# A change to a kernel

A Trainium2 kernel in raw Bass. Each change is traced through the code before it is run; then its result is given, and at the end why.

## The inputs

From the reference program:

~~~python
kernel_name = 'mk_gnn_resnorm_d4_gnn_r32_8ccc69'
~~~

The reference program's inputs, by name, type and shape:

~~~text
x: float32 [2048, 512]
src: int32 [32768]
dst: int32 [32768]
edge_attr_4: float32 [32768, 4]
edge_attr_64: float32 [32768, 64]
edge_attr_8: float32 [32768, 8]
edge_weight: float32 [32768]
L0_gnn_weight: float32 [512, 512]
L1_gnn_W_e: float32 [64, 512]
L1_gnn_b_e: float32 [512]
L1_gnn_W1: float32 [512, 1024]
L1_gnn_b1: float32 [1024]
L1_gnn_g1: float32 [1024]
L1_gnn_beta1: float32 [1024]
L1_gnn_W2: float32 [1024, 512]
L1_gnn_b2: float32 [512]
L1_gnn_g2: float32 [512]
L1_gnn_beta2: float32 [512]
L1_gnn_eps: float32 []
L2_gnn_W_up0: float32 [128, 128]
L2_gnn_W_up1: float32 [128, 128]
L2_gnn_W_mlp1: float32 [8, 64]
L2_gnn_W_mlp2: float32 [64, 64]
L2_gnn_W_mlp3: float32 [64, 64]
L2_gnn_W_mlp4: float32 [64, 512]
L2_gnn_W_out0: float32 [256, 128]
L2_gnn_W_out1: float32 [256, 128]
L3_gnn_W_self: float32 [512, 512]
L3_gnn_W_neigh: float32 [512, 512]
L3_gnn_bias: float32 [512]
L3_gnn_gamma: float32 [512]
L3_gnn_beta: float32 [512]
~~~

## The kernel

This version passes the check below. Parts that the changes do not touch are left out, as marked.

~~~python
from contextlib import ExitStack
import concourse.bass as bass
from concourse import mybir
F32 = mybir.dt.float32
I32 = mybir.dt.int32
F32R = mybir.dt.float32r
ALU = mybir.AluOpType
ACT = mybir.ActivationFunctionType
AX = mybir.AxisListType
P = 128
N = 2048
D = 512
E = 32768
NT = N // P
# ... lines 15 to 17 left out
ST = NG * GROUP // P
U = 16
H8 = 8
PADS = ST - ET
TURNS = ST // U
ETURNS = ET // U
G_ALL = 16 * ST // H8
EA, EF, NY = 64, 8, 4
SMALL = 16
C_EF, C_Y, C_SRC, C_LOC = 0, EF, EF + NY, EF + NY + 1
# ... lines 28 to 32 left out
def wait(eng, sem, value):
    if isinstance(value, int) and value <= 0:
        return
    eng.wait_ge(sem, value)
# ... lines 37 to 41 left out
def ahead(turn, k, per, end):
    turn_k = turn + k // per if k // per else turn
    if isinstance(turn_k, int) and turn_k >= end:
        return None
    return turn_k, k % per, turn * per + k
# ... lines 47 to 51 left out
        self.eng, self.sem, self.n = eng, sem, 0
# ... lines 53 to 56 left out
def build(nc, a):
    ctx = ExitStack()
    with ctx:
        def sb(name, shape, dt=F32, at=ctx):
            return at.enter_context(nc.sbuf_tensor(name, shape, dt))
        sems = {}
        def sem(name):
            if name not in sems:
                sems[name] = ctx.enter_context(nc.semaphore(name))
            return sems[name]
        def gate(eng):
            eng.sem_inc(sem("gates"), 1)
        slots_d = nc.dram_tensor("slots_by_dst", [P * ST, ROW], F32, kind="Internal").ap()
        table = [nc.dram_tensor(f"nodes_{k}", [N, D], F32, kind="Internal").ap() for k in (1, 2, 3)]
        proj0 = nc.dram_tensor("projected_0", [N, D], F32, kind="Internal").ap()
        slots_d_v = slots_d.rearrange("(p t) c -> p t c", p=P)
        x_res = sb("x_res", [P, NT, D])
        acc = sb("acc", [P, NT * 2 * D])
        small = sb("small", [P, ST, SMALL])
        gath = [sb(f"gath{k}", [P, D]) for k in range(H8)]
        wbuf = sb("wbuf", [P, 8192])
        we_hi = sb("we_hi", [P, D], F32R)
        we_lo = sb("we_lo", [P, D], F32R)
        be = sb("be", [P, D])
        wup = sb("wup", [P, 2, P])
        ident = sb("ident", [P, P])
        iota = sb("iota", [P, ST])
# ... lines 84 to 93 stand in the diff
        deg = sb("deg", [P, NT])
        eps1 = sb("eps1", [P, 1])
        bn_in = sb("bn_in", [P, 36])
        bank = [ctx.enter_context(nc.psum_tensor(f"bank{k}", [P, 512], F32)) for k in range(8)]
        edge_small = acc[:, 12288:16384].rearrange("p (t c) -> p t c", c=SMALL)
        is_bin = acc[:, 0:4096].rearrange("p (b t) -> p b t", b=NT)
        count = acc[:, 4096:8192].rearrange("p (b t) -> p b t", b=NT)
        slots0 = acc[:, 8192:8192 + 4 * ST].rearrange("p (t c) -> p t c", c=4)
        pad_in = acc[:, 11264:11264 + PADS * NT].rearrange("p (t b) -> p t b", b=NT)
        acc_n = acc[:, 0:NT * D].rearrange("p (n d) -> p n d", d=D)
        s0 = ExitStack()
# ... lines 105 to 126 left out
        before = sb("before", [P, NT], F32, s0)
# ... lines 128 to 141 left out
        dense0 = small_flat[:, 0:6 * D].rearrange("p (b d) -> p b d", b=6)
        oh0 = small_flat[:, 6 * D:6 * D + H8 * P].rearrange("p (k n) -> p k n", k=H8)
# ... lines 144 to 147 left out
        s1 = ExitStack()
# ... lines 149 to 151 left out
        msg = [sb(f"msg{k}", [P, D], F32, s1) for k in range(4)]
        oh1 = sb("oh1", [P, H8, P], F32, s1)
        s1.close()
        s1d = ExitStack()
# ... lines 156 to 165 left out
        s1d.close()
        aT = acc[:, :].rearrange("p (f n) -> p f n", f=8)
        s2 = ExitStack()
        slot2 = sb("slot2", [P, 2, H8, SMALL], F32, s2)
        ef_in2 = sb("ef_in2", [P, H8, SMALL], F32, s2)
        efT = sb("efT", [P, P], F32, s2)
        hid = [wbuf[:, 2048 + D * k:2048 + D * (k + 1)] for k in range(2)]
        last = [wbuf[:, 3072 + D * e:3072 + D * (e + 1)] for e in range(2)]
# ... lines 174 to 176 left out
        oh2 = sb("oh2", [P, H8, P], F32, s2)
        scaled = [sb(f"scaled{k}", [P, 4, P], F32, s2) for k in range(4)]
        s2.close()
        s2d = ExitStack()
        dn = [sb(f"dn{k}", [P, 8, P], F32, s2d) for k in range(2)]
        dnT = [sb(f"dnT{k}", [P, 8, P], F32, s2d) for k in range(2)]
        dz = [sb(f"dz{k}", [P, D], F32, s2d) for k in range(2)]
        dy = [sb(f"dy{k}", [P, D], F32, s2d) for k in range(2)]
        s2d.close()
        s3 = ExitStack()
        slot3 = sb("slot3", [P, 2, H8, SMALL], F32, s3)
        oh3 = sb("oh3", [P, H8, P], F32, s3)
        s3.close()
        iota_b = iota[:, 0:NT]
        b1, g1, be1 = (bn_in[:, 8 * k:8 * k + 8] for k in range(3))
        b2, g2, be2 = (bn_in[:, 24 + 4 * k:28 + 4 * k] for k in range(3))
        w0 = wbuf[:, 0:2048].rearrange("p (k n) -> p k n", k=4)
        w1 = wbuf[:, 0:4096].rearrange("p (k n) -> p k n", k=4)
        w2 = wbuf[:, 4096:8192].rearrange("p (k n) -> p k n", k=8)
        we_f = wbuf[:, 2048:2560]
        m1 = wbuf[:, 0:512].rearrange("p (j n) -> p j n", j=4)
        m2 = wbuf[:, 512:640]
        m3 = wbuf[:, 640:896].rearrange("p (e n) -> p e n", e=2)
        m4 = wbuf[:, 896:1408]
# ... lines 201 to 206 stand in the diff
        block = ctx.enter_context(nc.Block())
        @block.sync
        def _(sp):
            def load(dst, src, name):
                sp.dma_start(dst, src).then_inc(sem(name), 16)
# ... lines 212 to 216 left out
            load(x_res[:, :, :], a["x"].rearrange("(n p) d -> p n d", p=P), "s_x")
# ... lines 218 to 226 left out
            def stage_dst(i):
                for h in range(2):
                    t0 = i * U + h * H8
                    wait(sp, sem(f"s_scat_d{h}"), i * (16 * H8))
                    gate(sp)
# ... lines 232 to 266 left out
            def up(i):
                for s in range(2):
# ... lines 269 to 271 left out
                    sp.dma_start(table[1][bass.ds(n * P, P), :], gath[s][:, :]).then_inc(sem(f"L1_st{s}"), 16)
            turns(sp, NT // 2, up)
            def nodes3(i):
                for s in range(2):
                    n = i * 2 + s
                    sp.wait_ge(sem("L2_x"), n + 1)
                    gate(sp)
                    sp.dma_start(table[2][bass.ds(n * P, P), :], x_res[:, bass.ds(n, 1), :]).then_inc(sem("L2_st"), 16)
            turns(sp, NT // 2, nodes3)
            sp.wait_ge(sem("L2_mm"), NT)
# ... lines 282 to 284 left out
            def store(i):
                for s in range(2):
                    n = i * 2 + s
                    sp.wait_ge(sem("L3_y"), n + 1)
                    gate(sp)
                    sp.dma_start(a["out"][bass.ds(n * P, P), :], dy[s][:, :]).then_inc(sem(f"L3_st{s}"), 16)
            turns(sp, NT // 2, store)
            for s in range(2):
                sp.wait_ge(sem(f"L3_st{s}"), 16 * (NT // 2))
        @block.gpsimd
        def _(pool):
# ... lines 296 to 299 left out
            pool.memset(pad_d[:, EA + C_LOC:EA + C_LOC + 1], -1.0).then_inc(sem("s_pad"), 1)
            pool.memset(edge_small[:, :, :], 0.0).then_inc(sem("s_pad"), 1)
            pool.memset(ident[:, :], 0.0).then_inc(sem("s_id"), 1)
# ... lines 303 to 305 left out
            pool.memset(eps_ln[:, :], LN_EPS).then_inc(sem("s_ones"), 1)
# ... lines 307 to 319 left out
            def gather(L, source, ready, total, free):
                def body(i):
                    for j in range(U):
                        h, k = divmod(j, H8)
                        T = i * U + j
                        pool.wait_ge(sem(f"L{L}_idx"), i * 2 + h + 1)
                        wait(pool, sem(f"L{L}_{free}"), T - H8 + 1)
                        gate(pool)
                        pool.wait_ge(sem(ready), total)
                        pool.indirect_dma_start(gath[k][:, :], None, source,
                                                bass.IndirectOffsetOnAxis(ap=idx[:, h, k:k + 1], axis=0))\
                            .then_inc(sem(f"gath{k}"), 16)
# ... lines 332 to 344 left out
            pool.memset(acc[:, :], 0.0).then_inc(sem("s_az"), 1)
            pool.wait_ge(sem("L1_st0"), 16 * (NT // 2))
            gather(2, table[1], "L1_st1", 16 * (NT // 2), "prod")
            pool.wait_ge(sem("L2_hs"), NT)
            pool.memset(acc[:, 0:NT * D], 0.0).then_inc(sem("s_az"), 1)
            gather(3, table[2], "L2_st", 16 * NT, "seg")
        @block.scalar
        def _(act):
            act.wait_ge(sem("s_attr"), 32)
            act.wait_ge(sem("s_pad"), 2)
            nc.scalar.activation(edge_small[:, :, C_EF:C_EF + EF], ef_in, ACT.Copy).then_inc(sem("s_small"), 1)
            nc.scalar.activation(edge_small[:, :, C_Y:C_Y + NY], y_in, ACT.Copy).then_inc(sem("s_small"), 1)
            act.wait_ge(sem("s_key0"), 16)
            nc.scalar.activation(edge_small[:, :, C_SRC], key[0][:, :], ACT.Copy).then_inc(sem("s_small"), 1)
            act.wait_ge(sem("s_key1"), 16)
            nc.scalar.activation(dst_f[:, :], key[1][:, :], ACT.Copy).then_inc(sem("s_vals"), 1)
            act.wait_ge(sem("s_w"), 16)
            nc.scalar.activation(w_hi[:, :], w_in[:, :], ACT.Copy).then_inc(sem("s_vals"), 1)
            act.wait_ge(sem("s_small"), 3)
            act.wait_ge(sem("s_x"), 16)
            def copy0(i, ss):
                at_n = ahead(i, ss, 2, NT // 2)
                if at_n is None:
                    return
                _, s, n = at_n
                wait(act, sem("L0_tr"), n - 1)
                nc.scalar.activation(dense0[:, s, :], x_res[:, bass.ds(n, 1), :], ACT.Copy).then_inc(sem("L0_hs"), 1)
            def turned0(i, ss):
                at_n = ahead(i, ss, 2, NT // 2)
                if at_n is None:
                    return
                _, s, n = at_n
                act.wait_ge(sem("L0_tr"), n + 1)
                wait(act, sem("L0_mm"), n - 1)
                nc.scalar.activation(dense0[:, 2 + s, :], bank[6 + s][:, :], ACT.Copy).then_inc(sem("L0_hT"), 1)
# ... lines 380 to 382 left out
            def project0(i):
                for s in range(2):
# ... lines 385 to 389 left out
                    nc.scalar.activation(dense0[:, 4 + s, :], bank[4 + s][:, :], ACT.Copy).then_inc(sem("L0_pr"), 1)
                    act.wait_ge(sem("L0_pr"), n + 1)
                    act.dma_start(proj0[bass.ds(n * P, P), :], dense0[:, 4 + s, :]).then_inc(sem(f"L0_pst{s}"), 16)
# ... lines 393 to 405 left out
            def idx0(i):
                for h in range(2):
# ... lines 408 to 411 left out
                    nc.scalar.activation(idx[:, h], slots0[:, bass.ds(H * H8, H8), 0], ACT.Copy).then_inc(sem("L0_idx"), 1)
            turns(act, TURNS, idx0)
            def root(L, n, s):
                act.wait_ge(sem(f"L{L}_mv"), n + 1)
                nc.scalar.activation(std[:, s:s + 1], mv[:, s, 1:2], ACT.Sqrt, bias=eps_ln[:, :]).then_inc(sem(f"L{L}_std"), 1)
            def nodes0(i):
                for s in range(2):
# ... lines 419 to 421 left out
                    act.dma_start(table[0][bass.ds(n * P, P), :], dense0[:, 2 + s, :]).then_inc(sem(f"L0_st{s}"), 16)
            turns(act, NT // 2, nodes0)
            def small1(i, hh):
# ... lines 425 to 431 left out
                nc.scalar.activation(idx[:, h], chunk[:, h, :, EA + C_SRC], ACT.Copy).then_inc(sem("L1_idx"), 1)
            def turned1(i, qq):
# ... lines 434 to 439 left out
                nc.scalar.activation(rowT[q][:, :], bank[6 + q % 2][:, :], ACT.Copy).then_inc(sem("L1_rowT"), 1)
# ... lines 441 to 448 left out
            def high1(i, hh):
# ... lines 450 to 455 left out
                nc.scalar.activation(parts[h][:, :, 0:EA], chunk[:, h, :, 0:EA], ACT.Copy).then_inc(sem("L1_high"), 1)
# ... lines 457 to 475 left out
            def turned1n(i):
                for s in range(2):
                    n = i * 2 + s
                    act.wait_ge(sem("L1_ntr"), n + 1)
                    nc.scalar.activation(hT[:, :, bass.ds(n * P, P)],
                                         bank[s][:, :].rearrange("p (k n) -> p k n", k=4), ACT.Copy).then_inc(sem("L1_hT"), 1)
            turns(act, NT // 2, turned1n)
            def evac1(c):
                for f in range(8):
                    F = c * 8 + f
                    act.wait_ge(sem("L1_h1"), F + 1)
                    nc.scalar.activation(aT[:, f, bass.ds(c * 512, 512)], bank[2 + f % 4][:, :], ACT.Identity,
                                         bias=b1[:, f:f + 1]).then_inc(sem("L1_ev1"), 1)
            turns(act, 4, evac1)
            act.wait_ge(sem("L1_bmv"), 1)
            nc.scalar.activation(bstd[:, :], bmv[:, :, 1], ACT.Sqrt, bias=eps_ln[:, :]).then_inc(sem("L1_bstd"), 1)
            act.wait_ge(sem("L1_bn"), 1)
            def silu1(c):
                if isinstance(c, int) and c >= 4:
                    return
                for f in range(8):
                    at = aT[:, f, bass.ds(c * 512, 512)]
# ... lines 498 to 500 left out
            def second1(c):
                silu1(c + 1)
                for g in range(4):
                    act.wait_ge(sem("L1_h2"), c * 4 + g + 1)
                    nc.scalar.activation(hT[:, g, bass.ds(c * 512, 512)], bank[2 + g][:, :], ACT.Identity,
                                         bias=b2[:, g:g + 1]).then_inc(sem("L1_ev2"), 1)
            turns(act, 4, second1)
            act.wait_ge(sem("L1_bmv"), 2)
            nc.scalar.activation(bstd[:, 0:4], bmv[:, 0:4, 1], ACT.Sqrt, bias=eps_ln[:, :]).then_inc(sem("L1_bstd"), 1)
            act.wait_ge(sem("L1_bn"), 2)
            def act1(i):
                for s in range(2):
                    n = i * 2 + s
                    wait(act, sem("L1_btr"), n - 1)
                    for g in range(4):
                        ins = nc.scalar.activation(gath[2 + s][:, P * g:P * g + P], hT[:, g, bass.ds(n * P, P)], ACT.Silu,
                                                   bias=bshift[:, g:g + 1], scale=bscale[:, g:g + 1])
# ... lines 518 to 520 left out
            nc.scalar.activation(nstd[:, :], nmv[:, :, 1], ACT.Sqrt, bias=eps_ln[:, :]).then_inc(sem("L1_std"), 1)
            def keep1(i, ss):
                at_n = ahead(i, ss, 2, NT // 2)
                if at_n is None:
                    return
                _, s, n = at_n
                act.wait_ge(sem("L1_xn"), n + 1)
                nc.scalar.activation(x_res[:, bass.ds(n, 1), :], gath[4 + s][:, :], ACT.Copy).then_inc(sem("L1_x"), 1)
                act.wait_ge(sem("L1_utr"), n + 1)
                wait(act, sem("L1_umm"), n - 1)
                nc.scalar.activation(gath[6 + s][:, :], bank[2 + s][:, :], ACT.Copy).then_inc(sem("L1_uT"), 1)
            keep1(0, 0)
            def up1(i):
                for s in range(2):
# ... lines 535 to 538 left out
                    nc.scalar.activation(gath[s][:, :], bank[4 + s][:, :], ACT.Copy, scale=P ** -0.5).then_inc(sem("L1_ub"), 1)
            turns(act, NT // 2, up1)
            def slots2(i, hh):
# ... lines 542 to 548 left out
                nc.scalar.activation(idx[:, h], small[:, bass.ds(H * H8, H8), C_SRC], ACT.Copy).then_inc(sem("L2_idx"), 1)
            def attributes2(i, hh):
# ... lines 551 to 556 left out
                nc.scalar.activation(ef_in2[:, :, :], small[:, bass.ds(H * H8, H8), :], ACT.Copy).then_inc(sem("L2_ef"), 1)
            def turned2(i, hh):
# ... lines 559 to 564 left out
                nc.scalar.activation(efT[:, :], bank[7][:, 0:P], ACT.Copy).then_inc(sem("L2_efT"), 1)
            def hidden2(i, hh, k):
# ... lines 567 to 575 left out
                for e in range(2):
                    nc.scalar.activation(last[e], bank[6 + e][:, :], ACT.Silu, scale=C2).then_inc(sem("L2_h"), 1)
                wait(act, sem("L2_w"), (H - 1) * H8)
                wait(act, sem("L2_h"), H * 4 + 4)
                for e in range(2):
                    nc.scalar.activation(last_parts[h][e][:, :], last[e], ACT.Copy).then_inc(sem("L2_high"), 1)
            def scaled2(i, jj):
# ... lines 583 to 588 left out
                act.wait_ge(sem(f"gath{k}"), 2 * G_ALL + turn * 32 + 16 * h + 16)
                wait(act, sem("L2_prod"), T - 1)
                nc.scalar.activation(dot[j % 2][:, :], gath[k][:, P:2 * P], ACT.Copy, scale=y[:, 1:2]).then_inc(sem("L2_dot"), 1)
                act.wait_ge(sem("L2_oh"), T + 1)
                wait(act, sem("L2_seg"), T - 3)
                for m in range(4):
                    nc.scalar.activation(scaled[j % 4][:, m, :], oh2[:, k, :], ACT.Copy, scale=y[:, m:m + 1])\
# ... lines 596 to 616 left out
            turns(act, TURNS, edges2)
            def copy2(i, ss):
                at_n = ahead(i, ss, 2, NT // 2)
                if at_n is None:
                    return
                _, s, n = at_n
# ... lines 623 to 654 stand in the diff
                if at_n is None:
                    return
# ... lines 657 to 674 stand in the diff
            pe.wait_ge(sem("s_id"), 4)
            pe.wait_ge(sem("s_ones"), 4)
            def counts(k):
                pe.wait_ge(sem("s_rcount"), k + 1)
                nc.tensor.matmul(bank[0][:, 0:NT], tri[:, :], rcount[:, :], start=True, stop=True)
                nc.tensor.matmul(bank[1][:, 0:NT], ones[:, :], rcount[:, :], start=True, stop=True).then_inc(sem("s_counts"), 1)
            counts(0)
            def turn0(i, ss):
                at_n = ahead(i, ss, 2, NT // 2)
                if at_n is None:
                    return
                _, s, n = at_n
                pe.wait_ge(sem("L0_hs"), n + 1)
                wait(pe, sem("L0_hT"), n - 1)
                for k in range(4):
                    ins = nc.tensor.transpose(bank[6 + s][:, P * k:P * k + P], dense0[:, s, P * k:P * k + P], ident[:, :])
# ... lines 691 to 693 left out
            def nodes0(i):
                for s in range(2):
# ... lines 696 to 699 left out
                    for k in range(4):
                        ins = nc.tensor.matmul(bank[4 + s][:, :], dense0[:, 2 + s, P * k:P * k + P], w0[:, k, :],
# ... lines 702 to 710 left out
            def place0(i):
                for j in range(U):
                    t = i * U + j
                    pe.wait_ge(sem("s_onehots"), t + 1)
                    pe.wait_ge(sem("s_scaled"), t + 1)
                    for value in range(4):
                        ins = nc.tensor.matmul(bank[value][:, 0:ST], of_lane[j % 4][:, value, :], of_tile[j % 4][:, :],
                                               start=isinstance(i, int) and i == 0 and j == 0,
                                               stop=isinstance(i, int) and i == ETURNS - 1 and j == U - 1)
# ... lines 720 to 730 stand in the diff
                            wait(pe, sem(f"L{L}_acc"), i * 8 + j // 2 - 1)
                        b = j // 2 % 2
                        if L == 3:
                            nc.tensor.matmul(bank[2 + b][:, 0:2], oh[:, k, :], ones2[:, :], start=j % 2 == 0, stop=j % 2 == 1)
# ... lines 735 to 741 stand in the diff
                if at_q is None:
                    return
                turn, q, Q = at_q
                h = q // 2
                pe.wait_ge(sem("L1_part"), (turn * 2 + h) * 2 + 2)
                wait(pe, sem("L1_rowT"), Q - 1)
                for k in range(4):
                    ins = nc.tensor.transpose(bank[6 + q % 2][:, P * k:P * k + P],
                                              parts[h][:, 4 * (q % 2) + k, :].bitcast(F32), ident[:, :])
                ins.then_inc(sem("L1_tr"), 1)
            def mm1(i, jj):
                at_t = ahead(i, jj, U, TURNS)
                if at_t is None:
# ... lines 755 to 819 left out
            def uturn(i, ss):
                at_n = ahead(i, ss, 2, NT // 2)
                if at_n is None:
                    return
                _, s, n = at_n
# ... lines 825 to 847 left out
            def turn2(i, hh):
# ... lines 849 to 854 left out
                nc.tensor.transpose(bank[7][:, 0:P], ef_in2[:, :, :].rearrange("p t c -> p (t c)"), ident[:, :]).then_inc(sem("L2_tr"), 1)
# ... lines 856 to 889 left out
            def edges2(i):
                for j in range(U):
# ... lines 892 to 903 left out
                    first, last, b = j % 2 == 0, j % 2 == 1, j // 2 % 2
                    q, o = prod[j % 4], scaled[j % 4]
                    nc.tensor.matmul(bank[b][:, :], o[:, 0, :], q[:, 1:5, :], start=first, stop=last)
# ... lines 907 to 909 left out
                    nc.tensor.matmul(bank[2 + b][:, 3 * P:4 * P], oh2[:, j % H8, :], q[:, 5, :], start=False, stop=last,
                                     skip_group_check=True).then_inc(sem("L2_seg"), 1)
            turns(pe, TURNS, edges2)
            def turn2n(L, i, ss):
                at_n = ahead(i, ss, 2, NT // 2)
# ... lines 915 to 925 stand in the diff
            def nodes2(i):
                for s in range(2):
                    n = i * 2 + s
                    turn2n(2, i, s + 1)
                    pe.wait_ge(sem("L2_nT"), n * 2 + 2)
                    wait(pe, sem("L2_nz"), n - 1)
                    for m, (k0, k1) in enumerate(((0, 7), (4, 1), (5, 2), (6, 3))):
                        for r, k in enumerate((k0, k1)):
                            ins = nc.tensor.matmul(bank[4 + s][:, P * m:P * m + P], dnT[s][:, k, :], wo[:, 2 * min(m, 1) + r, :],
                                                   start=r == 0, stop=r == 1)
# ... lines 936 to 953 stand in the diff
        def _(dve):
            v = nc.vector
            step = Chain(dve, sem("s_step"))
            def bins(turn, k, loc, bin_of):
# ... lines 958 to 965 left out
                step(v.tensor_tensor_scan(count.rearrange("p b t -> p (b t)"), is_bin.rearrange("p b t -> p (b t)"), is_bin.rearrange("p b t -> p (b t)"), 0.0, ALU.add, ALU.bypass))
                step(v.memset(before[:, :], 0.0))
                step(v.tensor_copy(before[:, 1:NT], count[:, 0:NT - 1, ET - 1]))
                v.tensor_tensor(rcount[:, :], count[:, :, ET - 1], before[:, :], ALU.subtract).then_inc(sem("s_rcount"), 1)
                dve.wait_ge(sem("s_counts"), turn + 1)
                step(v.tensor_scalar(tot_i[:, :], bank[1][:, 0:NT], float(GROUP - 1), None, ALU.add))
                step(v.tensor_scalar(grp_i[:, :], tot_i[:, :], 8, None, ALU.arith_shift_right))
                step(v.tensor_copy(grp[:, :], grp_i[:, :]))
                step(v.tensor_tensor_scan(gend[:, :], grp[:, :], grp[:, :], 0.0, ALU.add, ALU.bypass))
                step(v.tensor_tensor(off[:, :], gend[:, :], grp[:, :], ALU.subtract))
                step(v.scalar_tensor_tensor(off[:, :], off[:, :], float(GROUP), bank[0][:, 0:NT], ALU.mult, ALU.add))
                step(v.scalar_tensor_tensor(off[:, :], off[:, :], -1.0, before[:, :], ALU.add, ALU.subtract))
                step(v.tensor_tensor(count, count, expand(off[:, :], 2, ET), ALU.add))
                step(v.tensor_tensor(is_bin, count, is_bin, ALU.mult))
                step(v.tensor_reduce(rank[:, :], is_bin.rearrange("p b t -> p t b"), AX.X, ALU.add))
# ... lines 981 to 983 left out
                if turn == 0:
                    step(v.scalar_tensor_tensor(row[:, :], lo_i[:, :], float(ST), hi_i[:, :], ALU.mult, ALU.add))
                    step(v.tensor_copy(held[:, :], bank[1][:, 0:NT]))
                    step(v.tensor_tensor_scan(pads_from[:, :], held[:, :], held[:, :], 0.0, ALU.add, ALU.bypass))
# ... lines 988 to 997 left out
                    step(v.scalar_tensor_tensor(pad_row[:, :], pad_lane[:, :], float(ST), pad_row[:, :], ALU.mult, ALU.add))
# ... lines 999 to 1004 left out
                step(v.tensor_reduce(gsum[:, :], gcmp, AX.X, ALU.add))
                step(v.tensor_scalar(bin_of[:, :], gsum[:, :], float(NT - 1), None, ALU.min))
            bins(0, 1, edge_small[:, :, C_LOC], bin_d)
# ... lines 1008 to 1010 left out
            v.tensor_scalar(loc_f[:, :], loc_f[:, :], 1.0, None, ALU.add).then_inc(sem("s_loc1"), 1)
            step(v.tensor_tensor(w_lo[:, :], w_in[:, :], w_hi[:, :], ALU.subtract))
            def onehots0(i):
                for j in range(U):
# ... lines 1015 to 1019 left out
                    for value, of in ((2, w_hi), (3, w_lo))[1 - j % 2:]:
                        ins = v.tensor_scalar(of_lane[j % 4][:, value, :], iota[:, 0:P], lane,
                                              of[:, bass.ds(t, 1)].bitcast(F32), ALU.is_equal, ALU.mult)
# ... lines 1023 to 1026 left out
            v.tensor_copy(slots0[:, :, 0], bank[0][:, 0:ST]).then_inc(sem("s_slots0"), 1)
            v.tensor_scalar(slots0[:, :, 1], bank[1][:, 0:ST], -1.0, None, ALU.add).then_inc(sem("s_slots0"), 1)
            v.tensor_tensor(slots0[:, :, 2], slots0[:, :, 2], bank[3][:, 0:ST], ALU.add).then_inc(sem("s_slots0"), 1)
            step(v.memset(acc[:, 0:NT * D], 0.0))
            def bin_registers(table_of, i):
# ... lines 1032 to 1038 stand in the diff
                        return
                    turn, j, T = at_t
                    h, k = divmod(j, H8)
                    dve.wait_ge(sem(f"L{L}_idx"), turn * 2 + h + 1)
                    wait(dve, sem(f"L{L}_seg"), T - H8 + 1)
                    if L == 0:
                        ins = v.tensor_scalar(oh[:, k, :], iota[:, 0:P], slot[:, h, k, 1:2], slot[:, h, k, 2:3],
                                              ALU.is_equal, ALU.mult)
                    else:
                        ins = v.tensor_scalar(oh[:, k, :], iota[:, 0:P], slot[:, h, k, col:col + 1], None, ALU.is_equal)
                    ins.then_inc(sem(f"L{L}_oh"), 1)
                for T in range(4):
                    onehot(0, T)
                def body(i):
                    regs = bin_registers(table_of, i)
# ... lines 1054 to 1059 stand in the diff
                            b = j // 2 % 2
                            wait(dve, sem(f"L{L}_acc"), G)
                            at = acc_n[:, bass.ds(regs[j // 2], 1), :]
                            if L == 3:
                                d = deg[:, bass.ds(regs[j // 2], 1)]
                                v.tensor_tensor(d, d, bank[2 + b][:, 0:1], ALU.add)
                            v.tensor_tensor(at, at, bank[b][:, :], ALU.add).then_inc(sem(f"L{L}_acc"), 1)
# ... lines 1067 to 1090 stand in the diff
                    v.tensor_tensor(y, x, be[:, :], ALU.add).then_inc(sem("L0_y"), 1)
            turns(dve, NT // 2, nodes0)
            step(v.memset(acc[:, 0:NT * D], 0.0))
            v.tensor_copy(we_hi[:, :], we_f[:, :]).then_inc(sem("s_wsplit"), 1)
            dve.wait_ge(sem("s_wsplit"), 1)
            v.tensor_tensor(we_lo[:, :], we_f[:, :], we_hi[:, :], ALU.subtract).then_inc(sem("s_wsplit"), 1)
            step(v.tensor_scalar(eps1[:, :], eps1[:, :], 1.0, None, ALU.add))
            def low1(i, hh):
                at_h = ahead(i, hh, 2, TURNS)
                if at_h is None:
# ... lines 1101 to 1104 left out
                for q in range(2):
                    at = slice(4 * q, 4 * q + 4)
                    v.tensor_tensor(parts[h][:, at, EA:2 * EA], chunk[:, h, at, 0:EA], parts[h][:, at, 0:EA], ALU.subtract)\
                        .then_inc(sem("L1_part"), 1)
            def add1(i, jj):
                at_t = ahead(i, jj, U, TURNS)
                if at_t is None:
# ... lines 1112 to 1116 left out
                v.tensor_scalar(oh1[:, k, :], iota[:, 0:P], small[:, bass.ds(T, 1), C_LOC], None, ALU.is_equal)\
                    .then_inc(sem("L1_oh"), 1)
                dve.wait_ge(sem("L1_mm"), T + 1)
                dve.wait_ge(sem(f"gath{k}"), G_ALL + turn * 32 + 16 * h + 16)
                wait(dve, sem("L1_seg"), T - 3)
                v.tensor_tensor(msg[j % 4][:, :], bank[j % 4][:, :], gath[k][:, :], ALU.add).then_inc(sem("L1_add"), 1)
# ... lines 1123 to 1126 left out
            def edges1(i):
                regs = bin_registers(bin_d, i)
                for j in range(U):
# ... lines 1130 to 1133 left out
                    if j % 2:
                        dve.wait_ge(sem("L1_seg"), T + 1)
                        wait(dve, sem("L1_acc"), i * 8 + j // 2)
                        at = acc_n[:, bass.ds(regs[j // 2], 1), :]
                        v.tensor_tensor(at, at, bank[4 + j // 2 % 2][:, :], ALU.add).then_inc(sem("L1_acc"), 1)
            turns(dve, TURNS, edges1)
            dve.wait_ge(sem("L1_acc"), NG)
            def own1(i):
                for s in range(2):
                    n = i * 2 + s
                    wait(dve, sem("L1_ntr"), n - 1)
                    v.scalar_tensor_tensor(gath[s][:, :], x_res[:, bass.ds(n, 1), :], eps1[:, 0:1], acc_n[:, bass.ds(n, 1), :],
                                           ALU.mult, ALU.add).then_inc(sem("L1_hs"), 1)
            turns(dve, NT // 2, own1)
            def batch(count_of, src, nf, evs):
# ... lines 1149 to 1163 left out
                v.tensor_tensor(sh, be, tm, ALU.subtract).then_inc(sem("L1_bn"), 1)
            batch(1, aT, 8, "L1_ev1")
            batch(2, hT, 4, "L1_ev2")
            def back1(i):
                for s in range(2):
                    n = i * 2 + s
                    at = x_res[:, bass.ds(n, 1), :]
                    dve.wait_ge(sem("L1_btr"), n + 1)
                    v.tensor_tensor(at, at, bank[s][:, :], ALU.add).then_inc(sem("L1_z"), 1)
                    dve.wait_ge(sem("L1_z"), n + 1)
                    v.bn_stats(nst[:, bass.ds(n, 1), :], x_res[:, bass.ds(n, 1), :]).then_inc(sem("L1_nst"), 1)
# ... lines 1175 to 1181 left out
            def norm1(i):
                for s in range(2):
# ... lines 1184 to 1186 left out
                    v.tensor_scalar(gath[4 + s][:, :], x_res[:, bass.ds(n, 1), :], nmv[:, bass.ds(n, 1), 0:1],
                                    nstd[:, bass.ds(n, 1)], ALU.subtract, ALU.mult).then_inc(sem("L1_xn"), 1)
# ... lines 1189 to 1222 left out
            def low2(i, hh):
                at_h = ahead(i, hh, 2, TURNS)
                if at_h is None:
                    return
                turn, h, H = at_h
                for e in range(2):
                    dve.wait_ge(sem("L2_high"), H * 2 + e + 1)
                    rest = last_parts[h][e][EA:2 * EA, :]
                    v.tensor_tensor(rest, last[e][EA:2 * EA, :], rest, ALU.subtract).then_inc(sem("L2_low"), 1)
# ... lines 1232 to 1234 left out
            v.tensor_tensor(we_lo[:, :], m4, we_hi[:, :], ALU.subtract).then_inc(sem("s_wsplit"), 1)
# ... lines 1236 to 1240 left out
            def edges2(i):
                regs = bin_registers(bin_d, i)
                for j in range(U):
# ... lines 1244 to 1247 left out
                    if j % 2:
                        b = j // 2 % 2
                        dve.wait_ge(sem("L2_seg"), T + 1)
                        wait(dve, sem("L2_acc"), i * 8 + j // 2)
                        for part in range(2):
                            at = acc2[:, bass.ds(regs[j // 2], 1), D * part:D * part + D]
                            ins = v.tensor_tensor(at, at, bank[2 * part + b][:, :], ALU.add)
# ... lines 1255 to 1308 stand in the diff
def kernel(**inputs):
    import numpy as np
    import concourse.bacc as bacc
    from concourse.bass_utils import run_bass_kernel_spmd
    arrays = {name: np.ascontiguousarray(inputs[name]) for name in _INS}
    arrays["w0"] = np.ascontiguousarray(np.asarray(inputs["L0_gnn_weight"]).T)
    arrays["w3"] = np.ascontiguousarray(np.concatenate(
# ... lines 1316 to 1319 left out
    arrays["be"] = np.ascontiguousarray(np.broadcast_to(np.asarray(inputs["L1_gnn_b_e"]), (P, D)))
    for k in ("bias", "gamma", "beta"):
        arrays[k] = np.ascontiguousarray(np.broadcast_to(np.asarray(inputs[f"L3_gnn_{k}"]), (P, D)))
# ... lines 1323 to 1325 left out
    aps["out"] = nc.dram_tensor("out", (N, D), F32, kind="ExternalOutput").ap()
# ... lines 1327 to 1329 left out
~~~

## The check

Each version is built for the chip and then run in the instruction-level simulator with its race detector on. The run must end, and the outputs must be finite and agree with the reference within bounds. A version can fail by a data race, a semaphore race, a deadlock, NaN or inf, wrong values, a read of memory that it has not written, or a refusal by the build. The simulator fills memory that was never written with NaN and refuses most reads of bytes that still belong to an earlier tile. The race detector takes semaphore waits and drains, with what follows from them, as order. Queue order serves between TensorE's matmuls and transposes, except in the row-tile case below; on another engine it does not order a compute instruction's write after an earlier compute instruction's read, whatever the distance. It also counts as data races, when nothing orders them, two engines on one PSUM bank and 32-partition quadrant, reads included; two matmuls from different row tiles of one tiling mode into one bank and quadrant; and two Pool instructions in which different Q7 cores both read or both write the same 16 partitions, the cores being counted from each operand's start partition. A wait on an engine's compute instruction covers its earlier compute instructions. Most reads of SBUF or PSUM bytes last written under another tensor's name are refused, padding included.

## Change 1, to the kernel above

~~~diff
--- before.py
+++ after.py
@@ -84,10 +84,10 @@
         bin_s = sb("bin_s", [P, NG], I32)
         bin_d = sb("bin_d", [P, NG], I32)
         idx = sb("idx", [P, 2, H8], I32)
-        stats = sb("stats", [P, 2, 6])
-        mv = sb("mv", [P, 2, 2])
-        std = sb("std", [P, 2])
-        rstd = sb("rstd", [P, 2])
+        stats = sb("stats", [P, 4, 6])
+        mv = sb("mv", [P, 4, 2])
+        std = sb("std", [P, 4])
+        rstd = sb("rstd", [P, 4])
         eps_ln = sb("eps_ln", [P, 1])
         rdeg = sb("rdeg", [P, NT])
         ones2 = sb("ones2", [P, 2])
@@ -201,6 +201,7 @@
         wo = wbuf[:, 1408:1920].rearrange("p (k n) -> p k n", k=4)
         w3 = wbuf[:, 0:4096].rearrange("p (k n) -> p k n", k=8)
         bias3, gamma3, beta3 = (wbuf[:, 4096 + D * k:4096 + D * (k + 1)] for k in range(3))
+        own = acc[:, NT * D:2 * NT * D].rearrange("p (n d) -> p n d", d=D)
         acc2 = acc[:, :].rearrange("p (n d) -> p n d", d=2 * D)
         C1, C2 = 1.0 / EF ** 0.5, SILU_2MOM / 8.0
         C_OUT = C2 / (16.0 * 10.0)
@@ -623,32 +624,41 @@
                 act.wait_ge(sem("L2_acc"), NG)
                 wait(act, sem("L2_ntr"), n - 1)
                 nc.scalar.activation(dn[s][:, :, :], acc2[:, bass.ds(n, 1), :], ACT.Copy).then_inc(sem("L2_hs"), 1)
-            def turned2n(L, i, ss):
+            def turned2n(i, ss):
                 at_n = ahead(i, ss, 2, NT // 2)
                 if at_n is None:
                     return
                 _, s, n = at_n
-                act.wait_ge(sem(f"L{L}_ntr"), n + 1)
-                wait(act, sem(f"L{L}_mm"), n - 1)
+                act.wait_ge(sem("L2_ntr"), n + 1)
+                wait(act, sem("L2_mm"), n - 1)
                 for b in range(2):
-                    nc.scalar.activation(dnT[s][:, 4 * b:4 * b + 4, :], bank[2 * s + b][:, :], ACT.Copy).then_inc(sem(f"L{L}_nT"), 1)
+                    nc.scalar.activation(dnT[s][:, 4 * b:4 * b + 4, :], bank[2 * s + b][:, :], ACT.Copy).then_inc(sem("L2_nT"), 1)
             copy2(0, 0)
             copy2(0, 1)
-            turned2n(2, 0, 0)
+            turned2n(0, 0)
             def nodes2(i):
                 for s in range(2):
                     n = i * 2 + s
                     copy2(i, s + 2)
-                    turned2n(2, i, s + 1)
+                    turned2n(i, s + 1)
                     root(2, n, s)
             turns(act, NT // 2, nodes2)
             def idx3(i):
+                own = not (isinstance(i, int) and i in (0, TURNS - 1))
+                n = i - 1
                 for h in range(2):
                     H = i * 2 + h
                     wait(act, sem("L3_seg"), (H - 1) * H8)
                     wait(act, sem("L3_oh"), (H - 1) * H8)
                     nc.scalar.activation(slot3[:, h], small[:, bass.ds(H * H8, H8), :], ACT.Copy)
                     nc.scalar.activation(idx[:, h], small[:, bass.ds(H * H8, H8), C_SRC], ACT.Copy).then_inc(sem("L3_idx"), 1)
+                    if own and h == 0:
+                        wait(act, sem("L3_xtr"), n)
+                        gate(act)
+                        nc.scalar.activation(dn[0][:, 0:4, :], x_res[:, bass.ds(n, 1), :], ACT.Copy).then_inc(sem("L3_xs"), 1)
+                if own:
+                    act.wait_ge(sem("L3_xtr"), n + 1)
+                    nc.scalar.activation(dnT[0][:, 0:4, :], bank[6][:, :], ACT.Copy).then_inc(sem("L3_xT"), 1)
             turns(act, TURNS, idx3)
             def copy3(i, ss):
                 at_n = ahead(i, ss, 2, NT // 2)
@@ -657,18 +667,31 @@
                 _, s, n = at_n
                 act.wait_ge(sem("L3_acc"), NG)
                 wait(act, sem("L3_ntr"), n - 1)
-                nc.scalar.activation(dn[s][:, 0:4, :], x_res[:, bass.ds(n, 1), :], ACT.Copy).then_inc(sem("L3_xs"), 1)
+                nc.scalar.activation(dn[s][:, 4:8, :], acc_n[:, bass.ds(n, 1), :], ACT.Copy).then_inc(sem("L3_hs"), 1)
+            def turned3(i, ss):
+                at_n = ahead(i, ss, 2, NT // 2)
+                if at_n is None:
+                    return
+                _, s, n = at_n
+                act.wait_ge(sem("L3_ntr"), n + 1)
+                wait(act, sem("L3_mm"), n - 1)
+                nc.scalar.activation(dnT[s][:, 4:8, :], bank[2 * s][:, :], ACT.Copy).then_inc(sem("L3_nT"), 1)
+            def root3(n, s):
+                act.wait_ge(sem("L3_mv"), n + 1)
+                nc.scalar.activation(std[:, s:s + 1], mv[:, s, 1:2], ACT.Sqrt, bias=eps_ln[:, :]).then_inc(sem("L3_std"), 1)
             copy3(0, 0)
             copy3(0, 1)
-            turned2n(3, 0, 0)
+            turned3(0, 0)
+            root3(0, 0)
             def nodes3(i):
                 for s in range(2):
                     n = i * 2 + s
+                    last = isinstance(n, int) and n == NT - 1
                     copy3(i, s + 2)
-                    turned2n(3, i, s + 1)
-                    for k in range(2):
-                        act.wait_ge(sem("L3_mv"), n * 2 + k + 1)
-                        nc.scalar.activation(std[:, k:k + 1], mv[:, k, 1:2], ACT.Sqrt, bias=eps_ln[:, :]).then_inc(sem("L3_std"), 1)
+                    turned3(i, s + 1)
+                    if not last:
+                        root3(n * 2 + 1, 1 - s)
+                    root3(n * 2 + (1 if last else 2), 2 + s)
             turns(act, NT // 2, nodes3)
         @block.tensor
         def _(pe):
@@ -720,11 +743,13 @@
                     ins.then_inc(sem("s_placed"), 1)
             turns(pe, ETURNS, place0)
             pe.wait_ge(sem("s_slots0"), 3)
-            def sums(L, oh, lead):
+            def sums(L, oh, aside=None):
                 def body(i):
                     for j in range(U):
                         h, k = divmod(j, H8)
                         T = i * U + j
+                        if aside is not None:
+                            aside(i, j)
                         pe.wait_ge(sem(f"L{L}_oh"), T + 1)
                         pe.wait_ge(sem(f"gath{k}"), L * G_ALL + i * 32 + 16 * h + 16)
                         if j % 2 == 0:
@@ -735,7 +760,7 @@
                         nc.tensor.matmul(bank[b][:, :], oh[:, k, :], gath[k][:, :], start=j % 2 == 0, stop=j % 2 == 1)\
                             .then_inc(sem(f"L{L}_seg"), 1)
                 turns(pe, TURNS, body)
-            sums(0, oh0, None)
+            sums(0, oh0)
             pe.wait_ge(sem("s_wsplit"), 2)
             def turn1(i, qq):
                 at_q = ahead(i, qq, 4, TURNS)
@@ -915,11 +940,11 @@
                 if at_n is None:
                     return
                 _, s, n = at_n
-                for name in (("L2_hs",) if L == 2 else ("L3_xs", "L3_hs")):
-                    pe.wait_ge(sem(name), n + 1)
-                wait(pe, sem(f"L{L}_nT"), (n - 1) * 2)
-                for k in range(8):
-                    ins = nc.tensor.transpose(bank[2 * s + k // 4][:, P * (k % 4):P * (k % 4) + P], dn[s][:, k, :], ident[:, :])
+                pe.wait_ge(sem(f"L{L}_hs"), n + 1)
+                wait(pe, sem(f"L{L}_nT"), (n - 1) * (2 if L == 2 else 1))
+                for k in (range(8) if L == 2 else range(4, 8)):
+                    at = bank[2 * s + (k // 4 if L == 2 else 0)]
+                    ins = nc.tensor.transpose(at[:, P * (k % 4):P * (k % 4) + P], dn[s][:, k, :], ident[:, :])
                 ins.then_inc(sem(f"L{L}_ntr"), 1)
             pe.wait_ge(sem("L2_acc"), NG)
             turn2n(2, 0, 0)
@@ -936,18 +961,33 @@
                     ins.then_inc(sem("L2_mm"), 1)
             turns(pe, NT // 2, nodes2)
             pe.wait_ge(sem("L2_nz"), NT)
-            sums(3, oh3, None)
-            pe.wait_ge(sem("s_w3"), 64)
+            def own3(i, j):
+                if j not in (2, 9) or isinstance(i, int) and i in (0, TURNS - 1):
+                    return
+                n = i - 1
+                if j == 2:
+                    pe.wait_ge(sem("L3_xs"), n + 1)
+                    for k in range(4):
+                        ins = nc.tensor.transpose(bank[6][:, P * k:P * k + P], dn[0][:, k, :], ident[:, :])
+                    ins.then_inc(sem("L3_xtr"), 1)
+                else:
+                    pe.wait_ge(sem("s_w3"), 64)
+                    pe.wait_ge(sem("L3_xT"), n + 1)
+                    wait(pe, sem("L3_kept"), n * 2)
+                    for k in range(4):
+                        ins = nc.tensor.matmul(bank[7][:, :], dnT[0][:, k, :], w3[:, k, :], start=k == 0, stop=k == 3)
+                    ins.then_inc(sem("L3_own"), 1)
+            sums(3, oh3, own3)
             pe.wait_ge(sem("L3_acc"), NG)
             turn2n(3, 0, 0)
             def nodes3(i):
                 for s in range(2):
                     n = i * 2 + s
                     turn2n(3, i, s + 1)
-                    pe.wait_ge(sem("L3_nT"), n * 2 + 2)
+                    pe.wait_ge(sem("L3_nT"), n + 1)
                     wait(pe, sem("L3_z"), n - 1)
-                    for k in range(8):
-                        ins = nc.tensor.matmul(bank[4 + s][:, :], dnT[s][:, k, :], w3[:, k, :], start=k == 0, stop=k == 7)
+                    for k in range(4, 8):
+                        ins = nc.tensor.matmul(bank[4 + s][:, :], dnT[s][:, k, :], w3[:, k, :], start=k == 4, stop=k == 7)
                     ins.then_inc(sem("L3_mm"), 1)
             turns(pe, NT // 2, nodes3)
         @block.vector
@@ -1032,7 +1072,7 @@
                 _, r = nc.values_load_multi_w_load_instructions(
                     table_of[0:1, bass.ds(i * 8, 8)], engines=[mybir.EngineType.DVE], min_val=0, max_val=NT - 1)
                 return r
-            def sums(L, oh, slot, col, table_of):
+            def sums(L, oh, slot, col, table_of, aside=None):
                 def onehot(i, jj):
                     at_t = ahead(i, jj, U, TURNS)
                     if at_t is None:
@@ -1054,6 +1094,8 @@
                     for j in range(U):
                         T = i * U + j
                         onehot(i, j + 4)
+                        if j == 12 and aside is not None:
+                            aside(i)
                         if j % 2:
                             dve.wait_ge(sem(f"L{L}_seg"), T + 1)
                             G = i * 8 + j // 2
@@ -1067,24 +1109,36 @@
                 turns(dve, TURNS, body)
             sums(0, oh0, slot0, 1, bin_s)
             dve.wait_ge(sem("L0_acc"), NG)
-            def norm(L, n, s, z, out):
+            def moments(L, n, s, z):
                 v.bn_stats(stats[:, s, :], z).then_inc(sem(f"L{L}_bs"), 1)
                 dve.wait_ge(sem(f"L{L}_bs"), n + 1)
                 gate(dve)
                 v.bn_aggr(mv[:, s, :], stats[:, s, :]).then_inc(sem(f"L{L}_mv"), 1)
+            def inverse(L, n, s):
                 dve.wait_ge(sem(f"L{L}_std"), n + 1)
                 v.reciprocal(rstd[:, s:s + 1], std[:, s:s + 1]).then_inc(sem(f"L{L}_rs"), 1)
                 dve.wait_ge(sem(f"L{L}_rs"), n + 1)
                 dve.wait_ge(sem(f"L{L}_mv"), n + 1)
+            def norm(L, n, s, z, out):
+                inverse(L, n, s)
                 return v.tensor_scalar(out, z, mv[:, s, 0:1], rstd[:, s:s + 1], ALU.subtract, ALU.mult)
             dve.wait_ge(sem("s_x"), 16)
             dve.wait_ge(sem("s_we"), 16 * 5)
+            def sum0(i, ss):
+                at_n = ahead(i, ss, 2, NT // 2)
+                if at_n is None:
+                    return
+                _, s, n = at_n
+                z = dense0[:, s, :]
+                v.tensor_tensor(z, acc_n[:, bass.ds(n, 1), :], x_res[:, bass.ds(n, 1), :], ALU.add).then_inc(sem("L0_z"), 1)
+                dve.wait_ge(sem("L0_z"), n + 1)
+                moments(0, n, s, z)
+            sum0(0, 0)
             def nodes0(i):
                 for s in range(2):
                     n = i * 2 + s
                     z, x, y = dense0[:, s, :], x_res[:, bass.ds(n, 1), :], dense0[:, 2 + s, :]
-                    v.tensor_tensor(z, acc_n[:, bass.ds(n, 1), :], x, ALU.add).then_inc(sem("L0_z"), 1)
-                    dve.wait_ge(sem("L0_z"), n + 1)
+                    sum0(i, s + 1)
                     norm(0, n, s, z, x).then_inc(sem("L0_x"), 1)
                     dve.wait_ge(sem("L0_x"), n + 1)
                     wait(dve, sem(f"L0_st{s}"), i * 16)
@@ -1255,54 +1309,76 @@
                         ins.then_inc(sem("L2_acc"), 1)
                     onehot2(i, j + 5)
             turns(dve, TURNS, edges2)
+            def sum2(i, ss):
+                at_n = ahead(i, ss, 2, NT // 2)
+                if at_n is None:
+                    return
+                _, s, n = at_n
+                z, x = dz[s], x_res[:, bass.ds(n, 1), :].rearrange("p o d -> p (o d)")
+                wait(dve, sem("L2_x"), n - 1)
+                dve.wait_ge(sem("L2_mm"), n + 1)
+                v.scalar_tensor_tensor(z[:, 0:P], bank[4 + s][:, 0:P], C_OUT, x[:, 0:P], ALU.mult, ALU.add)
+                v.scalar_tensor_tensor(z[:, P:D].rearrange("p (u m) -> p u m", m=3),
+                                       bank[4 + s][:, P:D].rearrange("p (m u) -> p u m", m=3), C_OUT,
+                                       x[:, P:D].rearrange("p (u m) -> p u m", m=3), ALU.mult, ALU.add).then_inc(sem("L2_nz"), 1)
+                dve.wait_ge(sem("L2_nz"), n + 1)
+                moments(2, n, s, z[:, :])
+            sum2(0, 0)
             def nodes2(i):
                 for s in range(2):
                     n = i * 2 + s
-                    z, x = dz[s], x_res[:, bass.ds(n, 1), :].rearrange("p o d -> p (o d)")
-                    dve.wait_ge(sem("L2_mm"), n + 1)
-                    v.scalar_tensor_tensor(z[:, 0:P], bank[4 + s][:, 0:P], C_OUT, x[:, 0:P], ALU.mult, ALU.add)
-                    v.scalar_tensor_tensor(z[:, P:D].rearrange("p (u m) -> p u m", m=3),
-                                           bank[4 + s][:, P:D].rearrange("p (m u) -> p u m", m=3), C_OUT,
-                                           x[:, P:D].rearrange("p (u m) -> p u m", m=3), ALU.mult, ALU.add).then_inc(sem("L2_nz"), 1)
-                    dve.wait_ge(sem("L2_nz"), n + 1)
-                    norm(2, n, s, z[:, :], x_res[:, bass.ds(n, 1), :]).then_inc(sem("L2_x"), 1)
+                    sum2(i, s + 1)
+                    norm(2, n, s, dz[s][:, :], x_res[:, bass.ds(n, 1), :]).then_inc(sem("L2_x"), 1)
             turns(dve, NT // 2, nodes2)
             dve.wait_ge(sem("s_az"), 2)
             dve.wait_ge(sem("s_ones"), 4)
-            sums(3, oh3, slot3, C_LOC, bin_d)
+            dve.wait_ge(sem("s_w3"), 64)
+            def own3(i):
+                if isinstance(i, int) and i in (0, TURNS - 1):
+                    return
+                n = i - 1
+                x = x_res[:, bass.ds(n, 1), :]
+                dve.wait_ge(sem("L3_own"), n + 1)
+                v.tensor_tensor(own[:, bass.ds(n, 1), :], bank[7][:, :], bias3, ALU.add).then_inc(sem("L3_kept"), 1)
+                dve.wait_ge(sem("L2_st"), 16 * NT)
+                v.tensor_tensor(x, x, beta3, ALU.add).then_inc(sem("L3_kept"), 1)
+            sums(3, oh3, slot3, C_LOC, bin_d, own3)
             dve.wait_ge(sem("L3_acc"), NG)
             step(v.tensor_scalar(deg[:, :], deg[:, :], 1.0, None, ALU.max))
             step(v.reciprocal(rdeg[:, :], deg[:, :]))
-            def mean3(i, ss):
+            dve.wait_ge(sem("L3_kept"), NT * 2)
+            def sum3(i, ss):
                 at_n = ahead(i, ss, 2, NT // 2)
                 if at_n is None:
                     return
                 _, s, n = at_n
-                wait(dve, sem("L3_ntr"), n - 1)
-                v.tensor_scalar(dn[s][:, 4:8, :], acc_n[:, bass.ds(n, 1), :].rearrange("p o (k c) -> p (o k) c", k=4),
-                                rdeg[:, bass.ds(n, 1)], None, ALU.mult).then_inc(sem("L3_hs"), 1)
-            mean3(0, 0)
-            mean3(0, 1)
-            dve.wait_ge(sem("s_w3"), 64)
+                wait(dve, sem("L3_n"), (n - 1) * 2)
+                dve.wait_ge(sem("L3_mm"), n + 1)
+                v.scalar_tensor_tensor(dz[s][:, :], bank[4 + s][:, :], rdeg[:, bass.ds(n, 1)], own[:, bass.ds(n, 1), :],
+                                       ALU.mult, ALU.add).then_inc(sem("L3_z"), 1)
+                dve.wait_ge(sem("L3_z"), n + 1)
+                moments(3, n * 2 - (0 if isinstance(n, int) and n == 0 else 1), s, dz[s][:, :])
+            def out3(n, s, last):
+                wait(dve, sem(f"L3_st{s}"), (n - s) * 8)
+                norm(3, n * 2 + (1 if last else 2), 2 + s, gath[s][:, :], dy[s][:, :]).then_inc(sem("L3_y"), 1)
+            sum3(0, 0)
             def nodes3(i):
                 for s in range(2):
                     n = i * 2 + s
-                    z, y = dz[s][:, :], dy[s][:, :]
-                    mean3(i, s + 2)
-                    dve.wait_ge(sem("L3_mm"), n + 1)
-                    v.tensor_tensor(z, bank[4 + s][:, :], bias3, ALU.add).then_inc(sem("L3_z"), 1)
-                    dve.wait_ge(sem("L3_z"), n + 1)
-                    norm(3, n * 2, 0, z, z).then_inc(sem("L3_n"), 1)
-                    dve.wait_ge(sem("L3_n"), n * 4 + 1)
-                    v.tensor_tensor(z, z, gamma3, ALU.mult).then_inc(sem("L3_n"), 1)
-                    dve.wait_ge(sem("L3_n"), n * 4 + 2)
-                    v.tensor_tensor(z, z, beta3, ALU.add).then_inc(sem("L3_n"), 1)
-                    dve.wait_ge(sem("L3_n"), n * 4 + 3)
-                    v.tensor_tensor(z, z, x_res[:, bass.ds(n, 1), :], ALU.add).then_inc(sem("L3_n"), 1)
-                    dve.wait_ge(sem("L3_n"), n * 4 + 4)
-                    wait(dve, sem(f"L3_st{s}"), i * 16)
-                    norm(3, n * 2 + 1, 1, z, y).then_inc(sem("L3_y"), 1)
+                    z, r = dz[s][:, :], gath[s][:, :]
+                    sum3(i, s + 1)
+                    inverse(3, n * 2 - (0 if isinstance(n, int) and n == 0 else 1), s)
+                    v.scalar_tensor_tensor(z, z, mv[:, s, 0:1], gamma3, ALU.subtract, ALU.mult).then_inc(sem("L3_n"), 1)
+                    dve.wait_ge(sem("L3_n"), n * 2 + 1)
+                    v.scalar_tensor_tensor(r, z, rstd[:, s:s + 1], x_res[:, bass.ds(n, 1), :], ALU.mult, ALU.add)\
+                        .then_inc(sem("L3_n"), 1)
+                    dve.wait_ge(sem("L3_n"), n * 2 + 2)
+                    last = isinstance(n, int) and n == NT - 1
+                    moments(3, n * 2 + (1 if last else 2), 2 + s, r)
+                    if not (isinstance(n, int) and n == 0):
+                        out3(n - 1, 1 - s, False)
             turns(dve, NT // 2, nodes3)
+            out3(NT - 1, 1, True)
 _INS = ["src", "dst", "x", "edge_attr_4", "edge_attr_64", "edge_attr_8", "edge_weight", "L1_gnn_W_e",
         "L1_gnn_W1", "L1_gnn_W2", "L2_gnn_W_up0", "L2_gnn_W_up1", "L2_gnn_W_mlp1", "L2_gnn_W_mlp2", "L2_gnn_W_mlp3",
         "L2_gnn_W_mlp4", "L2_gnn_W_out0", "L2_gnn_W_out1"]
~~~

### Trace

1. Hunks in order.
 - `stats`, `mv`, `std`, `rstd` grow from 2 to 4 slots.
 - New view `own = acc[:, 8192:16384]`.
 - ACT: `turned2n` becomes L2 only. `idx3` gains a copy of `x_res[n]` into `dn[0][:, 0:4, :]` (`L3_xs`) and a copy of `bank[6]` into `dnT[0][:, 0:4, :]` (`L3_xT`). `copy3` now copies `acc_n` into `dn[s][:, 4:8, :]` (`L3_hs`). `turned3` and `root3` are new.
 - PE: `sums` takes `aside`. `turn2n` handles 4 blocks for L3. `own3` transposes into bank 6 and multiplies into bank 7 (`L3_xtr`, `L3_own`). `nodes3` uses k = 4..7.
 - DVE: `sums` takes `aside`. `norm` splits into `moments` and `inverse`. `sum0`, `sum2`, `own3`, `sum3`, `out3` are new. `L3_kept` is new, and `gath[s]` serves as `r`.

2. Constants. `tot_i + GROUP - 1` shifted right by 8 gives GROUP = 256. The lines for NG are left out. If NG = 32768/256 + 16 = 144, then ST = 288 and TURNS = 18. The aside runs for i = 1..16, so n = 0..15, which is NT tiles. `L3_kept` then ends at 32 = `NT * 2`, which agrees.

3. Growth. The four buffers gain 2·6·4 + 2·2·4 + 8 + 8 = 80 bytes per partition. No sum is needed.

4. L0 and L2 lookahead. Does `moments(n+2)` overwrite `mv[s]` while norm n reads it? In L0, `dve.wait_ge(sem("L0_x"), n + 1)` follows norm n, and `sum0` for n+2 comes one iteration later. In L2, `wait(dve, sem("L2_x"), n - 1)` in `sum2` for tile m requires norm m-2 complete. ACT's read of `mv[s]` and its write of `std[s]` are covered by the `L_std` wait in `inverse`. `stats[s]` is covered by the `L_mv` wait there. `z` in `dense0[:, s]` or `dz[s]` has the same cover. These places close.

5. L3 counters. Moments run as number 0 (tile 0, first norm), 1 (tile 1, first), 2 (tile 0, second, slot 2), 3 (tile 2, first), 4 (tile 1, second, slot 3). For n = 0, `moments(3, n*2+2 = 2, 2, r)` is number 2. For n = 15, the second one is number 31. ACT issues `root3(0,0)`, then for n = 0 `root3(1,1)` and `root3(2,2)`, then for n = 1 `root3(3,0)` and `root3(4,3)`. The numbers and slots match. At n = 15 only `root3(31, 3)` runs, and `out3(15, 1, True)` waits for 32. This closes too.

6. `own` region. Who last read `acc[:, 8192:]`? ACT `copy2` read it through `acc2` under `L2_hs`. Pool waits `L2_hs` ≥ NT before its second `s_az`, and DVE waits `s_az` ≥ 2. The DVE writes under the name `acc` come before `sum3` reads them, with `L3_kept` ≥ 32 waited. The update of `x_res` with `beta3` follows `L2_st` = 256, and follows ACT's copy through `L3_own`, `L3_xT`, `L3_xtr` and `L3_xs`. Ordered.

7. Banks 6 and 7. L3 sums use banks 0 to 3. Bank 6 goes PE, ACT, PE: the next transposes wait for `L3_xs` n+1, which ACT issues after its bank 6 copy; `L3_xs` is an increment on a later ACT compute instruction than that copy, and a wait on an engine's compute instruction covers its earlier compute instructions. Bank 7 is guarded by `wait(pe, sem("L3_kept"), n * 2)`. No collision.

8. Where does `dn[0]` live? `s2d` opens after `s2.close()`, allocates `dn0`, `dn1`, `dnT0`, `dnT1`, `dz*`, `dy*`, and closes. `s3` then opens and allocates `slot3` (2·8·16·4 = 1024 bytes) and `oh3` (8·128·4 = 4096 bytes). Nothing stands between the close and the open, so both stacks start at the same base B. `dn0` takes B..B+4095, `slot3` takes B..B+1023, and `oh3` takes B+1024..B+5119. If the stack grew downwards the ranges would also share their first end, so `dn0` would still lie within `slot3` and `oh3`. The old code wrote `dn` for L3 only after `L3_acc` ≥ NG, when `slot3` and `oh3` were finished.

9. The new write is `nc.scalar.activation(dn[0][:, 0:4, :], ...)`, bytes B..B+2047, inside `idx3`. That covers all of `slot3` and `oh3[:, 0:2, :]`. `dnT[0]` begins at B+8192 and is clear of both.

10. First trip, i = 1, h = 0, H = 2. ACT waits `L3_seg` ≥ 8 and `L3_oh` ≥ 8, writes `slot3[:, 0]` and `idx[:, 0]`, then reaches `wait(act, sem("L3_xtr"), 0)`, which does nothing. `gate(act)` only increments a semaphore. Then it writes `dn[0]`. Are DVE's reads of `slot3[:, 1]` (bytes B+512..B+1023) for T = 8..15 ordered before that? ACT knows only `L3_oh` ≥ 8, and `L3_seg` ≥ 8 implies PE saw `L3_oh` ≥ 8. That covers T = 0..7. With the lead of 4, DVE issues the one-hots T = 8..11 at j = 4..7, and T = 12..15 at j = 8..11. None of T = 8..15 is ordered against the `dn[0]` write.

11. Could something else order them? DVE's one-hot for T = 8 waits for `L3_seg` ≥ 1 and `L3_idx` ≥ 2, neither tied to the new copy. `L3_xs` is waited only by PE. The write of `oh3[:, 0, :]` for T = 8 (B+1024..B+1535) and PE's read of it are likewise unordered with ACT's write. So the race exists on every schedule.

12. Consequences after it. DVE's one-hots for turn 1 read `slot3[:, 0]` after `idx` has signalled, while those bytes may hold `dn0` data. That would be a refused stale read or wrong one-hots. A middle trip, i = 9, repeats the same overlap.

13. Weighing. The unordered pair of ACT's `dn[0]` write with DVE's `slot3` and `oh3` accesses stands at the first executed aside and needs no particular timing. A read of bytes last written under another name follows it closely and is the nearest alternative. The remaining changes hold. The forecast is a data race in the third layer's sums.

Verdict before the run: it fails with a data race (chance of passing: 4 in 100).

### Result

The version read memory that it had not written, or went out of bounds.

~~~text
RuntimeError: Attempt to read data for sbuf tensor oh3 (id: 128) accessed memory that's potentially conflicting with
  - dn0 (line 61, 
~~~

## Trying a fix

Steps 8 to 10 found this: the refused read of `oh3` meets bytes that `dn0` wrote, and the message is cut after `line 61`. The copy needs bytes clear of `slot3` and `oh3`. `dn[1][:, 0:4, :]` overlaps `oh3` too; `dnT[1][:, 0:4, :]` starts at B+12288, unused in layer 3.

~~~diff
--- before.py
+++ after.py
@@ -656,5 +656,5 @@
                         wait(act, sem("L3_xtr"), n)
                         gate(act)
-                        nc.scalar.activation(dn[0][:, 0:4, :], x_res[:, bass.ds(n, 1), :], ACT.Copy).then_inc(sem("L3_xs"), 1)
+                        nc.scalar.activation(dnT[1][:, 0:4, :], x_res[:, bass.ds(n, 1), :], ACT.Copy).then_inc(sem("L3_xs"), 1)
                 if own:
                     act.wait_ge(sem("L3_xtr"), n + 1)
@@ -969,5 +969,5 @@
                     pe.wait_ge(sem("L3_xs"), n + 1)
                     for k in range(4):
-                        ins = nc.tensor.transpose(bank[6][:, P * k:P * k + P], dn[0][:, k, :], ident[:, :])
+                        ins = nc.tensor.transpose(bank[6][:, P * k:P * k + P], dnT[1][:, k, :], ident[:, :])
                     ins.then_inc(sem("L3_xtr"), 1)
                 else:
~~~

Both sides of the copy move to a buffer above the 5120 bytes of `slot3` and `oh3`. ACT's `L3_seg` wait of 8 orders its first write after the second layer's reads of `dnT[1]`, and `L3_xtr` orders the later ones. `turned3` uses only blocks 4 to 7. No space or count changes. The risk is a fault in the layer 3 tail that never ran, or a base address that the left-out lines shift. Chance of passing: 85 in 100.

The patched version passed the check.

The pass confirms that moving the copy off the bytes of `slot3` and `oh3` cures the refused read. Both edits are one move and were not tested apart, and the patched version was not run on a chip. No wait is added and nothing of the change is given up. By the printed sizes, `dn[1][:, 4:8, :]`, from B+6144, is also clear of `oh3` and idle until `copy3`.

## Why change 1 failed

The deciding rule comes from the check: most reads of bytes last written under another tensor's name are refused. In the kernel before the change, `copy3` and `mean3` wrote `dn` for the third layer only after `L3_acc` ≥ NG, when the one-hots had been used.

A chip can be harmed too (not run): the code gives both tensors the same bytes and no wait separates them, so `x_res` values can replace one-hots.

The trace in hindsight. Steps 8 to 11 found the overlap and the missing order correctly. The error is the ranking in step 13: "A read of bytes last written under another name follows it closely and is the nearest alternative." It assumed, untested, that the unordered pair would be reported before the refused read. The missing order is real as well, but the failing run did not report it as a race.

Step 12 followed only DVE's later read of `slot3[:, 0]`. The nearer victim was in step 11's own bytes, `oh3` at offsets 1024 to 1535. DVE can fill them after `L3_seg` ≥ 1, ACT can write `dn0` over them after `L3_seg` ≥ 8, and PE then reads `oh3[:, k, :]` for T = 8. Carrying that one-hot to its matmul would have shown a refused read and favoured that outcome.

To carry over. When a change moves a write to a buffer from a closed allocation scope into an earlier phase, compare its byte range with the tensors allocated after the close, and follow the overwritten bytes to their next read under the other name before choosing between a race and a refused read.
